# A change to a kernel

A Trainium2 kernel in Tile for eight cores. Each change is traced through the code before it is run; then its result is given, and at the end why.

## The inputs

From the reference program:

~~~python
kernel_name = 'mk_seq_postln_d1_jaxref_r4_5ff36b'
~~~

The reference program's inputs, by name, type and shape, before any split over the cores:

~~~text
L0_attn_x: bfloat16 [8, 512, 256]
L0_attn_W_disp: bfloat16 [256, 256]
L0_attn_W_val: bfloat16 [256, 256]
L0_attn_rel_pos_emb: bfloat16 [64, 16]
L0_attn_strain_fused_w: bfloat16 [32, 16]
L0_attn_strain_fused_b: bfloat16 [32]
L0_attn_pos_proj_w: bfloat16 [16, 16]
L0_attn_bond_out_w: bfloat16 [1, 16]
L0_attn_damage_out_w: bfloat16 [1, 16]
L0_attn_damage_out_b: bfloat16 [1]
L0_attn_c_proj_w: bfloat16 [256, 256]
L0_ffn_W1: bfloat16 [1024, 256]
L0_ffn_b1: bfloat16 [1024]
L0_ffn_W2: bfloat16 [256, 1024]
L0_ffn_b2: bfloat16 [256]
~~~

## The kernel

This version passes the check below.

~~~python
import concourse.bass as bass
from concourse import mybir
A = mybir.ActivationFunctionType
O = mybir.AluOpType
X = mybir.AxisListType.X
ENG = mybir.EngineType
F32 = mybir.dt.float32
BF = mybir.dt.bfloat16
T = 512
PAD = 64
TP = T + PAD
DG = 16
CHUNKS = [(0, 256, 4), (256, 128, 8), (384, 128, 8)]
EPS = 1e-5
T0 = 6.0
LAT = 0.13
RINGS = {"psu": 2, "lb": 1, "ld": 1, "misc": 2, "U": 3, "V": 2, "t_": 2, "L": 1, "E": 1, "H": 1, "WT": 1, "at": 2}
def input_shard_spec():
    return {"L0_attn_x": (("core_a", "core_b", "hbm"), None, None)}
def view(ap, off, dims):
    return bass.AP(ap.tensor, ap.offset + off, [list(ap.ap[0])] + [list(d) for d in dims])
class Node:
    def __init__(self, eng, cost, fn, deps, pri, after, alloc, use):
        self.eng, self.cost, self.fn, self.pri, self.after = eng, cost, fn, pri, after
        self.deps = [d for d in deps if d is not None]
        self.alloc = alloc
        self.users = {a: [self] for a in alloc}
        self.end = None
        for tag, owner in use:
            owner.users[tag].append(self)
            self.deps.append(owner)
class Plan:
    def __init__(self):
        self.nodes = []
        self.fill = self.last = None
    def add(self, eng, cost, fn, deps=(), pri=0.0, after=0.0, alloc=(), use=()):
        n = Node(eng, cost, fn, deps, pri, after, alloc, use)
        self.nodes.append(n)
        return n
    def emit(self, free):
        rings = {t: [] for t in RINGS}
        todo = {}
        for n in self.nodes:
            todo.setdefault(n.eng, []).append(n)
        left = len(self.nodes)
        while left:
            best = None
            for eng, ns in todo.items():
                cand = []
                for n in ns:
                    t = max(n.after, free[eng])
                    ok = True
                    for d in n.deps:
                        if d.end is None:
                            ok = False
                            break
                        t = max(t, d.end + (LAT if d.eng != eng else 0.06))
                    if not ok:
                        continue
                    for tag in n.alloc:
                        ring = rings[tag]
                        if len(ring) >= RINGS[tag]:
                            for u in ring[-RINGS[tag]].users[tag]:
                                if u.end is None:
                                    ok = False
                                    break
                                t = max(t, u.end + (LAT if u.eng != eng else 0))
                        if not ok:
                            break
                    if ok:
                        cand.append((t, n))
                if not cand:
                    continue
                t0 = min(c[0] for c in cand)
                t, n = min((c for c in cand if c[0] <= t0 + 0.15), key=lambda c: (c[1].pri, c[0]))
                if best is None or t < best[0]:
                    best = (t, n)
            t, n = best
            gap = t - free[n.eng]
            if n.eng == "PE" and gap > 0.3 and self.fill is not None and self.last.end is not None:
                self.fill(int(gap * 0.75 / 0.11))
            n.fn()
            n.end = t + n.cost
            free[n.eng] = n.end
            for tag in n.alloc:
                rings[tag].append(n)
            todo[n.eng].remove(n)
            left -= 1
        return max(free.values())
def kernel(tc, ins, outs):
    nc = tc.nc
    with (
        tc.sbuf_pool(name="const", bufs=1) as cp,
        tc.sbuf_pool(name="work", bufs=2) as wp,
        tc.psum_pool(name="pu", bufs=2) as pu,
        tc.psum_pool(name="pl", bufs=1) as pl,
        tc.psum_pool(name="pm", bufs=2) as pm,
        tc.manual_schedule(engines={ENG.PE, ENG.Activation, ENG.DVE, ENG.Pool}),
    ):
        body(tc, nc, ins, outs[0], cp, wp, pu, pl, pm)
def body(tc, nc, ins, out, cp, wp, pu, pl, pm):
    x_d = ins["L0_attn_x"]
    NC = len(CHUNKS)
    plan = Plan()
    PE, ACT, DVE, POOL, SP = "PE", "ACT", "DVE", "POOL", "SP"
    def misc(shape, dt, name):
        return pm.tile(shape, dt, name=name, tag="misc")
    warm = cp.tile([1, 2], F32, name="warm")
    nc.vector.memset(warm[:], 0.0)
    fill = cp.tile([128, 512], BF, name="fill")
    nc.vector.memset(fill[:], 0.0)
    xn = cp.tile([128, 4, 256], BF, name="xn")
    xr = x_d[0].rearrange("(a p) c -> p a c", p=128)
    wf = cp.tile([32, 16], BF, name="wf")
    wd = cp.tile([128, 2, 256], BF, name="wd")
    rel = cp.tile([64, 16], BF, name="rel")
    pw = cp.tile([16, 16], BF, name="pw")
    vec = cp.tile([128, 5], BF, name="vec")
    sb = ins["L0_attn_strain_fused_b"][:]
    db = ins["L0_attn_damage_out_b"][:]
    wb_ = ins["L0_attn_bond_out_w"][0]
    wd_ = ins["L0_attn_damage_out_w"][0]
    nc.scalar.dma_start(out=wd[:], in_=ins["L0_attn_W_disp"].rearrange("(g p) c -> p g c", p=128))
    nc.sync.dma_start(out=wf[:], in_=ins["L0_attn_strain_fused_w"][:, :])
    nc.sync.dma_start(out=xn[:, 0:2, :], in_=xr[:, 0:2, :])
    nc.scalar.activation(warm[:, 0:1], warm[:, 0:1], A.Gelu)
    for j in (1, 0):
        nc.sync.dma_start(out=vec[:, j : j + 1], in_=bass.AP(sb.tensor, sb.offset + 16 * j, [[0, 8], [1, 16], [1, 1]]))
    nc.sync.dma_start(out=rel[:], in_=ins["L0_attn_rel_pos_emb"][:, :])
    nc.sync.dma_start(out=pw[:], in_=ins["L0_attn_pos_proj_w"][:, :])
    for j, t in ((2, wb_), (3, wd_)):
        nc.sync.dma_start(out=vec[:, j : j + 1], in_=bass.AP(t.tensor, t.offset, [[0, 8], [1, 16], [1, 1]]))
    nc.sync.dma_start(out=vec[:, 4:5], in_=bass.AP(db.tensor, db.offset, [[0, 128], [1, 1]]))
    nc.sync.dma_start(out=xn[:, 2:4, :], in_=xr[:, 2:4, :])
    wv = cp.tile([128, 2, 256], BF, name="wv")
    nc.sync.dma_start(out=wv[:], in_=ins["L0_attn_W_val"].rearrange("(g p) c -> p g c", p=128))
    w1 = cp.tile([128, 8, 256], BF, name="w1")
    nc.sync.dma_start(out=w1[:], in_=ins["L0_ffn_W1"].rearrange("(a p) c -> p a c", p=128))
    w2 = cp.tile([128, 2, 1024], BF, name="w2")
    nc.sync.dma_start(out=w2[:], in_=ins["L0_ffn_W2"].rearrange("(a p) f -> p a f", p=128))
    cw = cp.tile([128, 2, 256], BF, name="cw")
    nc.sync.dma_start(out=cw[:], in_=ins["L0_attn_c_proj_w"].rearrange("(g p) c -> p g c", p=128))
    b1r = cp.tile([4, 2, 128], BF, name="b1r")
    nc.sync.dma_start(out=b1r[:], in_=ins["L0_ffn_b1"].rearrange("(b a c) -> a b c", a=4, b=2))
    b2r = cp.tile([1, 256], BF, name="b2r")
    nc.sync.dma_start(out=b2r[:], in_=ins["L0_ffn_b2"].rearrange("(a c) -> a c", a=1))
    ident = cp.tile([128, 128], BF, name="ident")
    nc.gpsimd.memset(ident[:], 1.0)
    hm = cp.tile([128, 8], BF, name="hm")
    nc.gpsimd.memset(hm[:], 1.0)
    nc.gpsimd.affine_select(ident[:], ident[:], [[-1, 128]], O.is_equal, 0.0, base=0, channel_multiplier=1)
    nc.gpsimd.affine_select(hm[:], hm[:], [[-16, 8]], O.is_ge, 0.0, base=0, channel_multiplier=1)
    nc.gpsimd.affine_select(hm[:], hm[:], [[16, 8]], O.is_ge, 0.0, base=15, channel_multiplier=-1)
    nident = cp.tile([128, 128], BF, name="nident")
    nc.gpsimd.memset(nident[:], -1.0)
    nc.gpsimd.affine_select(nident[:], nident[:], [[-1, 128]], O.is_equal, 0.0, base=0, channel_multiplier=1)
    xT = cp.tile([128, 2, TP], BF, name="xT")
    Pb = cp.tile([128, 2, TP], BF, name="Pb")
    Pd = cp.tile([128, 2, TP], BF, name="Pd")
    Pe = cp.tile([128, 2, T], BF, name="Pe")
    nc.vector.memset(Pb[:, :, 0:PAD], 0.0)
    nc.vector.memset(Pd[:, :, 0:PAD], 0.0)
    WO = cp.tile([128, 2, 4, 32], BF, name="WO")
    nc.vector.memset(WO[:], 0.0)
    onec = cp.tile([128, 1], BF, name="onec")
    nc.vector.memset(onec[:], 1.0)
    ones1 = cp.tile([1, 128], BF, name="ones1")
    nc.vector.memset(ones1[:], 1.0)
    ind4 = ident[0:4, 0:4]
    mhalf = cp.tile([128, 1], F32, name="mhalf")
    nc.vector.memset(mhalf[:], -0.5)
    onf = cp.tile([128, 128], F32, name="onf")
    nc.vector.memset(onf[:], 1.0)
    def filler(cnt, n=256):
        for _ in range(cnt):
            nc.tensor.matmul(idle[0][:, 0:n], fill[:, 0:128], fill[:, 0:n], start=True, stop=True)
    idle = [pl.tile([128, 512], F32, name="ld", tag="ld")]
    filler(6)
    wfr = cp.tile([32, 8, 16], BF, name="wfr")
    nc.vector.tensor_copy(wfr[:], view(wf[:], 0, [[0, 8], [1, 16]]))
    pf = misc([128, 32], F32, "pf")
    nc.tensor.matmul(pf[:], wfr[:].rearrange("p a b -> p (a b)"), ident[0:32, 0:32], start=True, stop=True)
    bd = cp.tile([128, 2, 8, 16], BF, name="bd")
    for ty in (1, 0):
        nc.vector.tensor_tensor(
            bd[:, ty], view(pf[:], ty * 16, [[0, 8], [1, 16]]), view(hm[:], 0, [[1, 8], [0, 16]]), O.mult
        )
    WcT = cp.tile([128, 2, 2, 2, 128], BF, name="WcT")
    def combine_pe(ty, ct):
        ps = misc([128, 2, 128], F32, "psw")
        for g in range(2):
            nc.tensor.matmul(
                ps[:, g], wd[:, g, ct * 128 : (ct + 1) * 128], bd[:, ty].rearrange("p b c -> p (b c)"),
                start=True, stop=True,
            )
        return ps
    def combine_out(ty, ct, ps, copy):
        copy(WcT[:, ty, ct], ps[:])
    vecf = cp.tile([128, 5], F32, name="vecf")
    def turn_x_pe(a0, ct):
        ps = misc([128, 256], BF, "psx")
        for a in range(2):
            nc.tensor.transpose(ps[:, a * 128 : (a + 1) * 128], xn[:, a0 + a, ct * 128 : (ct + 1) * 128], ident[:])
        return ps
    def turn_x_out(a0, ct, ps, copy):
        copy(xT[:, ct, PAD + a0 * 128 : PAD + a0 * 128 + 256], ps[:])
    def project_pe(a0, ty, g):
        c0 = PAD + a0 * 128
        ps = misc([128, 256], F32, "psp")
        for ct in range(2):
            nc.tensor.matmul(ps[:], WcT[:, ty, ct, g], xT[:, ct, c0 : c0 + 256], start=ct == 0, stop=ct == 1)
        return ps
    def project_out(a0, ty, g, ps, copy):
        c0 = PAD + a0 * 128
        copy((Pd if ty else Pb)[:, g, c0 : c0 + 256], ps[:])
    def project_bias(a0):
        c0 = PAD + a0 * 128
        nc.vector.tensor_scalar(
            Pe[:, :, a0 * 128 : a0 * 128 + 256], Pd[:, :, c0 : c0 + 256], vecf[:, 1:2], None, O.subtract
        )
    two = (nc.scalar.copy, nc.vector.tensor_copy)
    pss = [combine_pe(1, ct) for ct in range(2)]
    for ct in range(2):
        combine_out(1, ct, pss[ct], two[ct])
    pss = [turn_x_pe(0, ct) for ct in range(2)]
    for ct in range(2):
        turn_x_out(0, ct, pss[ct], two[1 - ct])
    nc.vector.tensor_copy(vecf[:, 1:2], vec[:, 1:2])
    pss = [project_pe(0, 1, g) for g in range(2)]
    for g in range(2):
        project_out(0, 1, g, pss[g], two[g])
    project_bias(0)
    idr = cp.tile([16, 8, 16], BF, name="idr")
    relT = cp.tile([16, 64], BF, name="relT")
    pwT = cp.tile([16, 128], BF, name="pwT")
    pos = cp.tile([128, 64], F32, name="pos")
    def rel_pe():
        ps = misc([16, 64], BF, "psr")
        nc.tensor.transpose(ps[:], rel[:], ident[0:64, 0:64])
        return ps
    def rel_out(ps):
        nc.vector.tensor_copy(relT[:], ps[:])
    def pw_pe():
        ps = misc([16, 128], F32, "psr2")
        nc.tensor.matmul(ps[:], pw[:], idr[:].rearrange("p a b -> p (a b)"), start=True, stop=True)
        return ps
    def pw_out(ps):
        nc.vector.tensor_copy(pwT[:], ps[:])
    def pos_pe():
        ps = misc([128, 64], F32, "psr3")
        nc.tensor.matmul(ps[:], pwT[:], relT[:], start=True, stop=True)
        return ps
    def pos_out(ps):
        nc.vector.tensor_copy(vecf[:, 0:1], vec[:, 0:1])
        nc.vector.tensor_scalar(pos[:], ps[:], vecf[:, 0:1], None, O.add)
    g0b = cp.tile([128, 1], F32, name="g0b")
    g0d = cp.tile([128, 1], F32, name="g0d")
    hbd = cp.tile([128, 1], F32, name="hbd")
    Gb = [cp.tile([128, DG, 2, 256], BF, name=f"Gb{i}") for i in range(2)]
    Gd = [cp.tile([128, DG, 2, 256], BF, name=f"Gd{i}") for i in range(2)]
    for i in range(2):
        for u in range(4):
            d0 = 16 * i + 4 * u
            if d0:
                for G in (Gb, Gd):
                    nc.gpsimd.memset(G[i][:, 4 * u : 4 * u + 4, :, 0:d0], 0.0)
    mW = cp.tile([2, 2, 16], BF, name="mW")
    nc.gpsimd.memset(mW[:], 0.0)
    nc.gpsimd.affine_select(mW[:], mW[:], [[-1, 2], [0, 16]], O.not_equal, 1.0, base=0, channel_multiplier=1)
    mR = wp.tile([2, 64, 32], BF, name="mR", tag="WT", bufs=1)
    Zs = {}
    for w in sorted({n // 8 for _, n, _ in CHUNKS}):
        Zs[w] = cp.tile([128, w * (w + 64)], BF, name=f"Z{w}")
    VP = [cp.tile([96, 8, 256], BF, name=f"VP{i}") for i in range(2)]
    vt = cp.tile([128, 4, 256], BF, name="vt")
    Sel = cp.tile([128, 8, 2, 128], BF, name="Sel")
    pmask = cp.tile([128, 2], F32, name="pmask")
    def edge_mask():
        nc.gpsimd.memset(mR[:], 0.0)
        nc.gpsimd.affine_select(mR[:], mR[:], [[-1, 64], [1, 32]], O.is_ge, -1e30, base=0, channel_multiplier=32)
    def clear_z(w):
        nc.gpsimd.memset(Zs[w][:], 0.0)
    def make_sel():
        nc.gpsimd.memset(VP[0][0:64, 0:2], 0.0)
        nc.gpsimd.memset(Sel[:], 1.0)
        nc.gpsimd.affine_select(
            Sel[:], Sel[:], [[-16, 8], [-8, 2], [-1, 8], [0, 16]], O.is_equal, 0.0, base=0, channel_multiplier=1
        )
    def small_vectors():
        nc.vector.tensor_copy(vecf[:, 2:5], vec[:, 2:5])
        nc.vector.tensor_scalar(hbd[:], vecf[:, 4:5], 0.5, None, O.mult)
        for ty in range(2):
            nc.vector.tensor_scalar(
                view(WO[:], ty * 128, [[40, 4], [1, 8]]), view(hm[:], 0, [[0, 4], [1, 8]]),
                vecf[:, 2 + ty : 3 + ty], None, O.mult,
            )
        nc.vector.tensor_reduce(pmask[:], view(hm[:], 0, [[1, 2], [2, 4]]), X, O.add)
    def pair(cost_pe, fpe, cost_dve, fdve, deps=(), pri=0.0, after=0.0):
        box = []
        a = plan.add(PE, cost_pe, lambda: box.append(fpe()), deps, pri, after, alloc=["misc"])
        return plan.add(DVE, cost_dve, lambda: fdve(box[0]), (), pri, use=[("misc", a)])
    n_idr = plan.add(DVE, 0.1, lambda: nc.vector.tensor_copy(idr[:], view(ident[0:16, :], 0, [[0, 8], [1, 16]])),
                     pri=0)
    n_comb = [
        pair(0.25, lambda ct=ct: combine_pe(0, ct), 0.33, lambda ps, ct=ct: combine_out(0, ct, ps, nc.vector.tensor_copy),
             pri=T0 - 4)
        for ct in range(2)
    ]
    n_rel = pair(0.2, rel_pe, 0.1, rel_out, pri=T0 - 3.8)
    n_pw = pair(0.2, pw_pe, 0.2, pw_out, [n_idr], T0 - 3.6)
    n_pos = [pair(0.2, pos_pe, 0.3, pos_out, [n_rel, n_pw], T0 - 3)]
    n_pos += [
        pair(0.45, lambda g=g: project_pe(0, 0, g), 0.33, lambda ps, g=g: project_out(0, 0, g, ps, nc.vector.tensor_copy),
             n_comb, T0 - 3.2)
        for g in range(2)
    ]
    n_small = plan.add(DVE, 0.6, small_vectors, pri=T0 + 6, after=6.0)
    n_mask = plan.add(POOL, 4.2, edge_mask, pri=T0 + 2)
    n_sel = plan.add(POOL, 5.0, make_sel, pri=T0 + 30)
    n_clear = {w: plan.add(POOL, 2.0, lambda w=w: clear_z(w), pri=T0 + 28) for w in Zs}
    xdone = [
        pair(0.25, lambda ct=ct: turn_x_pe(2, ct), 0.2,
             lambda ps, ct=ct: turn_x_out(2, ct, ps, nc.vector.tensor_copy), pri=T0 + 8, after=T0 + 2)
        for ct in range(2)
    ]
    pdone = [
        pair(0.3, lambda ty=ty, g=g: project_pe(2, ty, g), 0.33,
             lambda ps, ty=ty, g=g: project_out(2, ty, g, ps, nc.vector.tensor_copy), xdone, T0 + 18)
        for ty in range(2) for g in range(2)
    ]
    pdone.append(plan.add(DVE, 0.22, lambda: project_bias(2), pdone, T0 + 20))
    wvT = cp.tile([128, 2, 256], BF, name="wvT")
    cwT = cp.tile([128, 2, 2, 256], BF, name="cwT")
    def turn_w(src, ct):
        ps = misc([128, 256], BF, "pst")
        for g in range(2):
            nc.tensor.transpose(ps[:, g * 128 : (g + 1) * 128], src[:, g, ct * 128 : (ct + 1) * 128], ident[:])
        return ps
    def cw_out(ps, ct):
        for e in range(2):
            nc.vector.tensor_scalar(cwT[:, ct, e], ps[:], pmask[:, e : e + 1], None, O.mult)
    n_wv = [
        pair(0.25, lambda ct=ct: turn_w(wv, ct), 0.2, lambda ps, ct=ct: nc.vector.tensor_copy(wvT[:, ct], ps[:]),
             pri=T0 + 18, after=T0 + 4)
        for ct in range(2)
    ]
    n_cw = [
        pair(0.25, lambda ct=ct: turn_w(cw, ct), 0.7, lambda ps, ct=ct: cw_out(ps, ct), [n_small], T0 + 40, T0 + 6)
        for ct in range(2)
    ]
    def values_pe(a):
        ps = misc([128, 256], F32, "psv")
        for ct in range(2):
            nc.tensor.matmul(
                ps[:], xT[:, ct, PAD + a * 128 : PAD + a * 128 + 128], wvT[:, ct], start=ct == 0, stop=ct == 1
            )
        return ps
    n_val = [
        pair(0.3, lambda a=a: values_pe(a), 0.35, lambda ps, a=a: nc.vector.tensor_copy(vt[:, a], ps[:]),
             n_wv + (xdone if a >= 2 else []), T0 + 22)
        for a in range(4)
    ]
    def windows(ci):
        t0, n, _ = CHUNKS[ci]
        w = n // 8
        for c in range(8):
            base = t0 + c * w - 64
            s0 = max(0, base)
            while s0 < base + w + 64:
                s1 = min(base + w + 64, (s0 // 128 + 1) * 128)
                p0 = s0 % 128
                nc.sync.dma_start(out=VP[ci % 2][s0 - base : s1 - base, c], in_=vt[p0 : p0 + s1 - s0, s0 // 128])
                s0 = s1
    ab = cp.tile([128, 2], F32, name="ab")
    th = cp.tile([128, 2], F32, name="th")
    nth = cp.tile([128, 2], F32, name="nth")
    W1T = cp.tile([128, 2, 1024], BF, name="W1T")
    W2T = cp.tile([128, 8, 256], BF, name="W2T")
    def magnitude(j, i):
        w = (w1, w2)[j]
        nc.vector.tensor_reduce(
            ab4[:, j, i : i + 1], w[:].rearrange("p a c -> p (a c)")[:, i * 512 : (i + 1) * 512], X, O.add,
            apply_absolute_value=True,
        )
    ab4 = cp.tile([128, 2, 4], F32, name="ab4")
    def thresholds_pe():
        ps = misc([128, 2], F32, "psab")
        nc.tensor.matmul(ps[:], onf[:], ab[:], start=True, stop=True)
        return ps
    def thresholds_out(ps):
        nc.vector.tensor_scalar(th[:], ps[:], 1.0 / (1024 * 256), 1e-8, O.mult, O.max)
        nc.vector.tensor_scalar(th[:], th[:], 0.5, None, O.mult)
        nc.vector.tensor_scalar(nth[:], th[:], -1.0, None, O.mult)
    Q = {}
    def quantize(j, step):
        w = (w1, w2)[j][:].rearrange("p a c -> p (a c)")
        if step == 0:
            Q["a"] = wp.tile([128, 2048], BF, name="qa", tag="E", bufs=1)
            Q["b"] = wp.tile([128, 2048], BF, name="qb", tag="H", bufs=1)
            nc.vector.tensor_scalar(Q["a"][:], w, th[:, j : j + 1], None, O.is_gt)
        elif step == 1:
            nc.vector.tensor_scalar(Q["b"][:], w, nth[:, j : j + 1], None, O.is_lt)
        else:
            nc.vector.tensor_tensor(w, Q["a"][:], Q["b"][:], O.subtract)
    mags = [
        plan.add(DVE, 0.6, lambda j=j, i=i: magnitude(j, i), pri=T0 + 6 + 1.5 * (4 * j + i), after=T0 + 3 + 2 * j)
        for j in range(2) for i in range(4)
    ]
    n_ab = plan.add(DVE, 0.1, lambda: nc.vector.tensor_reduce(ab[:], ab4[:], X, O.add), mags, T0 + 18)
    n_th = pair(0.3, thresholds_pe, 0.4, thresholds_out, [n_ab], T0 + 18)
    n_q = []
    for j in range(2):
        q0 = plan.add(DVE, 0.75, lambda j=j: quantize(j, 0), [n_th] + n_q[-1:], T0 + 26, alloc=["E", "H"])
        q1 = plan.add(DVE, 0.75, lambda j=j: quantize(j, 1), [], T0 + 26, use=[("H", q0)])
        n_q.append(plan.add(DVE, 1.2, lambda j=j: quantize(j, 2), [q1], T0 + 26, use=[("E", q0), ("H", q0)]))
    def turn_w1(ct, f4):
        ps = misc([128, 512], BF, "pst")
        for f in range(4):
            nc.tensor.transpose(ps[:, f * 128 : (f + 1) * 128], w1[:, f4 * 4 + f, ct * 128 : (ct + 1) * 128], ident[:])
        return ps
    def turn_w2(f2):
        ps = misc([128, 2, 256], BF, "pst")
        for f in range(2):
            for dt_ in range(2):
                ft = f2 * 2 + f
                nc.tensor.transpose(ps[:, f, dt_ * 128 : (dt_ + 1) * 128], w2[:, dt_, ft * 128 : (ft + 1) * 128], ident[:])
        return ps
    n_w1 = [
        pair(0.5, lambda ct=ct, f4=f4: turn_w1(ct, f4), 0.35,
             lambda ps, ct=ct, f4=f4: nc.vector.tensor_copy(W1T[:, ct, f4 * 512 : (f4 + 1) * 512], ps[:]),
             [n_q[0]], T0 + 50)
        for ct in range(2) for f4 in range(2)
    ]
    n_w2 = [
        pair(0.5, lambda f2=f2: turn_w2(f2), 0.35,
             lambda ps, f2=f2: nc.vector.tensor_copy(W2T[:, f2 * 2 : f2 * 2 + 2], ps[:]), [n_q[1]], T0 + 60)
        for f2 in range(4)
    ]
    units = [(ci, j, u) for ci, (t0, n, du) in enumerate(CHUNKS) for j in range(64 // DG) for u in range(DG // du)]
    Us, Ls, PMs, S = {}, {}, {}, {}
    due = T0
    wait_g = {}
    seg_nodes = {}
    gelu_nodes = {}
    every = cp.tile([128, 8, 4, 256], BF, name="every")
    def add_unit(ci, j, u):
        nonlocal due
        t0, n, du = CHUNKS[ci]
        k0 = du * u
        d0 = j * DG + k0
        lo = max(0, d0 - t0)
        m = n - lo
        c0 = PAD + t0 + lo
        f = 1 if d0 == 0 else 0
        kd = 256 // n
        nv = du // (2 * kd)
        gb = Gb[j % 2][:, :, :, 0:n]
        gd = Gd[j % 2][:, :, :, 0:n]
        frac = m / n
        key = (ci, j, u)
        start = key == units[0]
        pdeps = pdone if t0 >= 256 else []
        bdeps = pdone if t0 >= 256 else n_pos[1:]
        gdeps = wait_g.get(j % 2, [])
        def bond_sub():
            U = Us[key] = wp.tile([128, du, 2, n], BF, name="U", bufs=3)
            nc.vector.tensor_tensor(
                U[:, f:, :, lo:n],
                view(Pb[:], c0 - d0 - f, [[-1, du - f], [TP, 2], [1, m]]),
                view(Pb[:], c0, [[0, du - f], [TP, 2], [1, m]]),
                O.subtract,
            )
        def bond_add():
            U = Us[key]
            for k in range(f, du):
                d = d0 + k
                nc.vector.tensor_scalar(U[:, k, :, lo:n], U[:, k, :, lo:n], pos[:, 63 - d : 64 - d], None, O.add)
        def bond_act():
            U = Us.pop(key)
            nc.scalar.activation(gb[:, k0 + f : k0 + du, :, lo:n], U[:, f:, :, lo:n], A.Gelu)
            if start:
                nc.scalar.activation(g0b[:], pos[:, 63:64], A.Gelu)
        b1 = plan.add(DVE, 0.07 + 1.07 * frac, bond_sub, bdeps, due - 4, alloc=["U"])
        b2 = plan.add(DVE, du * (0.06 + n * frac / 1930), bond_add, n_pos[:1], due - 4, use=[("U", b1)])
        deps = list(gdeps)
        mine = []
        box = {}
        def dmg_pe(v):
            ps = box[v] = pu.tile([128, 2, kd, 2, n], F32, name="psu")
            fv = f if v == 0 else 0
            for neg in range(2):
                for b in range(2):
                    d = d0 + (2 * v + b) * kd
                    fb = fv if b == 0 else 0
                    if fb == kd:
                        continue
                    rhs = (
                        view(Pe[:], c0 - PAD, [[0, kd - fb], [T, 2], [1, m]]) if neg
                        else view(Pd[:], c0 - d - fb, [[-1, kd - fb], [TP, 2], [1, m]])
                    )
                    nc.tensor.matmul(
                        ps[:, b, fb:, :, lo:n], (nident if neg else ident)[:], rhs, start=neg == 0, stop=neg == 1
                    )
        def dmg_act(v):
            ps = box.pop(v)
            fv = f if v == 0 else 0
            pv = ps[:].rearrange("p b k g t -> p (b k) g t")
            ka = k0 + 2 * v * kd
            nc.scalar.activation(gd[:, ka + fv : ka + 2 * kd, :, lo:n], pv[:, fv:, :, lo:n], A.Gelu)
            if start and v == 0:
                nc.scalar.activation(g0d[:], vecf[:, 1:2], A.Gelu)
        pooled = len(gelu_nodes) >= 2
        kv = nv * kd
        def pool_sub():
            V = box["V"] = wp.tile([128, kv, 2, n], BF, name="V")
            d = d0 + du - kv
            nc.gpsimd.tensor_tensor(
                V[:, :, :, lo:n],
                view(Pd[:], c0 - d, [[-1, kv], [TP, 2], [1, m]]),
                view(Pe[:], c0 - PAD, [[0, kv], [T, 2], [1, m]]),
                O.subtract,
            )
        def pool_act():
            nc.scalar.activation(gd[:, k0 + du - kv : k0 + du, :, lo:n], box.pop("V")[:, :, :, lo:n], A.Gelu)
        acts = []
        for v in range(nv // 2 if pooled else nv):
            p = plan.add(PE, 1.06 * frac, lambda v=v: dmg_pe(v), pdeps, due - 2 + 0.9 * v, alloc=["psu"])
            a = plan.add(ACT, 0.05 + 0.855 * frac, lambda v=v: dmg_act(v), deps, due + 0.9 * v - (1 if start else 0),
                         use=[("psu", p)])
            acts.append(a)
        if pooled:
            p = plan.add(POOL, 0.06 + 1.96 * frac, pool_sub, pdeps, due - 4, alloc=["V"])
            acts.append(plan.add(ACT, 0.09 + 0.855 * frac, pool_act, deps, due + 0.9, use=[("V", p)]))
        a = plan.add(ACT, 0.09 + 1.71 * frac, bond_act, deps + [b2], due + 1, use=[("U", b1)])
        acts.append(a)
        gz = S.get("g0")
        if f:
            for G, g0, d in ((gd, g0d, acts[0]), (gb, g0b, acts[-1])):
                acts.append(plan.add(
                    POOL, 0.6, lambda G=G, g0=g0: nc.gpsimd.tensor_copy(G[:, 0], view(g0[:], 0, [[0, 2], [0, n]])),
                    [d] if start else gdeps + [gz], due - 30,
                ))
        if start:
            S["g0"] = acts[nv]
        gelu_nodes[key] = acts
        due += 0.2 + 3.43 * frac
    acc = {}
    def add_contract(ci, j, lo, hi, si, deps):
        t0, n, du = CHUNKS[ci]
        w = n // 8
        nd = hi - lo
        gb = Gb[j % 2][:, :, :, 0:n]
        gd = Gd[j % 2][:, :, :, 0:n]
        edge = t0 == 0
        box = {}
        def con(ty):
            G = (gb, gd)[ty]
            dst = box[ty] = pl.tile([128, nd, w], F32, name=("lb", "ld")[ty], tag=("lb", "ld")[ty])
            masked = edge and ty == 0
            if masked:
                nc.tensor.matmul(
                    dst[0:32], mW[:].rearrange("p a b -> p (a b)"), mR[:, j * DG + lo : j * DG + hi, :],
                    start=True, stop=False, tile_position=(0, 0),
                )
            for k in range(4):
                for q in range(4):
                    e, g = k // 2, k % 2
                    c = 2 * q + e
                    nc.tensor.matmul(
                        dst[32 * q : 32 * q + 32], WO[:, ty, k], G[:, lo:hi, g, c * w : (c + 1) * w],
                        start=k == 0 and not (masked and q == 0), stop=k == 3, tile_position=(0, 32 * q),
                    )
        def tanh():
            box["t"] = wp.tile([128, nd, w], F32, name="t_", bufs=2)
            nc.scalar.activation(box["t"][:], box[1][:], A.Tanh, bias=hbd[:], scale=0.5)
        def stt():
            if si == 0:
                Ls[ci] = wp.tile([128, 64, w], F32, name="L", bufs=1)
                PMs[ci] = wp.tile([128, 5, w], F32, name="PM")
            L = Ls[ci][:, j * DG + lo : j * DG + hi, :]
            nc.vector.scalar_tensor_tensor(L, box["t"][:], -5.0, box[0][:], O.mult, O.add)
        def pmax():
            L = Ls[ci][:, j * DG + lo : j * DG + hi, :]
            nc.vector.tensor_reduce(PMs[ci][:, si], L.rearrange("p d i -> p i d"), X, O.max)
        cost = 0.27 * 4 * nd * w / 512
        deps = deps + [n_small] + S.get("con", [])
        c1 = plan.add(PE, cost, lambda: con(1), deps, due, alloc=["ld"])
        c0 = plan.add(PE, cost, lambda: con(0), deps + ([n_mask] if edge else []), due + 0.1, alloc=["lb"])
        S["con"] = [c1, c0]
        t = plan.add(ACT, 0.15 + nd * w / 1150, tanh, [], due - 8, alloc=["t_"], use=[("ld", c1)])
        if si == 0:
            s = plan.add(DVE, 0.07 + nd * w / 950, stt, [], due, alloc=["L"], use=[("lb", c0), ("t_", t)])
            S["L", ci] = s
        else:
            s = plan.add(DVE, 0.07 + nd * w / 950, stt, [], due, use=[("lb", c0), ("t_", t), ("L", S["L", ci])])
        m = plan.add(DVE, 0.07 + nd * w / 950, pmax, [s], due, use=[("L", S["L", ci])])
        seg_nodes.setdefault(ci, []).append(m)
        return [c1, c0]
    def open_collective(ci):
        t0, n, _ = CHUNKS[ci]
        a0, nt = t0 // 128, n // 128
        dst = every[:, :, a0 : a0 + nt, :].rearrange("p r a c -> p r (a c)")
        ctx = tc.collective(replica_groups=[list(range(8))], shared_outs=[dst], sems=1)
        S["cc"] = (ctx, ctx.__enter__(), dst)
    def add_norm(src, dst, pe, base, deps=()):
        box = {}
        def stats():
            stt = wp.tile([128, 6], F32, name="stt", bufs=4)
            nc.vector.bn_stats(stt[:], src())
            mv = box["mv"] = wp.tile([128, 2], F32, name="mv", bufs=4)
            nc.vector.bn_aggr(mv[:], stt[:])
            va = box["va"] = wp.tile([128, 1], F32, name="va", bufs=4)
            nc.vector.tensor_scalar(va[:], mv[:, 1:2], EPS, None, O.add)
        def root():
            rs = box["rs"] = wp.tile([128, 1], F32, name="rs", bufs=4)
            nc.gpsimd.tensor_tensor(rs[:], box["va"][:], mhalf[:], O.pow)
        def apply():
            nc.vector.tensor_scalar(dst(), src(), box["mv"][:, 0:1], box["rs"][:], O.subtract, O.mult)
        s = plan.add(DVE, 0.73, stats, deps, base, use=[("misc", pe)])
        r = plan.add(POOL, 0.52, root, [s], base)
        return plan.add(DVE, 0.45, apply, [r], base, use=[("misc", pe)])
    prev_pv = {}
    def add_attend(ci):
        t0, n, _ = CHUNKS[ci]
        w = n // 8
        nt = n // 128
        ctile = 128 // w
        kk = w + 64
        last = ci == NC - 1
        base = due - 20
        Z, vp = Zs[w], VP[ci % 2]
        Zv = Z[:].rearrange("p (i s) -> p i s", s=kk)
        B = {}
        halves = 2 if last else 1
        hw = w // halves
        def peak():
            B["mx"] = wp.tile([128, w], F32, name="mx")
            ns = len(seg_nodes[ci])
            nc.vector.tensor_reduce(B["mx"][:], PMs[ci][:, 0:ns].rearrange("p j i -> p i j"), X, O.max)
        def shift(h):
            if h == 0:
                B["E"] = wp.tile([128, 64, w], BF, name="E", bufs=1)
            sl = slice(h * hw, (h + 1) * hw)
            (nc.vector if last else nc.gpsimd).tensor_tensor(
                B["E"][:, :, sl], Ls[ci][:, :, sl], view(B["mx"][:], h * hw, [[0, 64], [1, hw]]), O.subtract
            )
        def expo(h):
            nc.scalar.activation(
                view(Z[:], 64 + h * hw * (kk + 1), [[-1, 64], [kk + 1, hw]]), B["E"][:, :, h * hw : (h + 1) * hw], A.Exp
            )
            if h == halves - 1:
                nc.scalar.activation(warm[:, 0:1], warm[:, 1:2], A.Gelu)
        pk = plan.add(DVE, 0.15, peak, seg_nodes[ci], base)
        eng, rate = (DVE, 930) if last else (POOL, 510)
        sh, ex = [], []
        for h in range(halves):
            if h == 0:
                s = plan.add(eng, 0.1 + 64 * hw / rate, lambda: shift(0), [pk], base, alloc=["E"], use=[("L", S["L", ci])])
            else:
                s = plan.add(eng, 0.1 + 64 * hw / rate, lambda h=h: shift(h), [pk, sh[0]], base, use=[("E", sh[0]), ("L", S["L", ci])])
            sh.append(s)
        for h in range(halves):
            deps = [sh[h], n_clear[w]]
            ex.append(plan.add(
                ACT, 0.1 + 64 * hw / 1150 + (1.4 if h == 0 else 0) + (1.4 if h == halves - 1 else 0),
                lambda h=h: expo(h), deps, base, use=[("E", sh[0])],
            ))
        wt_owner = None
        turned = []
        def turn_pe(b):
            if b == 0:
                B["WT"] = wp.tile([kk, w, 128], BF, name="WT", bufs=1)
            ps = B["tp", b] = misc([128, 8, 128], BF, "psz")
            for i in range(8):
                nc.tensor.transpose(ps[0:kk, i], Zv[:, b * 8 + i], ident[:])
        def turn_out(b):
            nc.vector.tensor_copy(B["WT"][:, b * 8 : b * 8 + 8], B.pop(("tp", b))[0:kk])
        for b in range(w // 8):
            e = ex[b * 8 // hw]
            if b == 0:
                p = wt_owner = plan.add(PE, 0.55, lambda: turn_pe(0), [e, n_mask], base, alloc=["WT", "misc"])
            else:
                p = plan.add(PE, 0.55, lambda b=b: turn_pe(b), [e], base, alloc=["misc"], use=[("WT", wt_owner)])
            turned.append(plan.add(DVE, 0.62, lambda b=b: turn_out(b), [], base, use=[("misc", p), ("WT", wt_owner)]))
        def sums():
            B["SM"] = misc([128, w], F32, "SM")
            for i in range(w):
                nc.tensor.matmul(B["SM"][:, i : i + 1], B["WT"][:, i], onec[0:kk], start=True, stop=True)
        def recip():
            B["rc"] = wp.tile([128, w], BF, name="rc")
            with nc.allow_low_precision(reason="row scale, multiplied into a bf16 product"):
                nc.vector.reciprocal(B["rc"][:], B.pop("SM")[:])
        sm = plan.add(PE, 0.03 * w, sums, turned, base + 0.1, alloc=["misc"], use=[("WT", wt_owner)])
        rc = plan.add(DVE, 0.17, recip, [], base, use=[("misc", sm)])
        proj_done = []
        x1s = B["x1"] = []
        norm1 = []
        x1t_done = []
        def weigh(tt, ft):
            AT = B["AT", tt, ft] = misc([128, 2, 128], F32, "AT")
            for cl in range(ctile):
                c = tt * ctile + cl
                for q in range(4):
                    hp = ft * 4 + q
                    nc.tensor.matmul(
                        AT[32 * q : 32 * q + 32, :, cl * w : (cl + 1) * w], vp[0:kk, c, hp * 32 : hp * 32 + 32],
                        view(B["WT"][:], c * 16 + 2 * hp, [[1, 2], [128, w]]),
                        start=True, stop=True, tile_position=(0, 32 * q),
                    )
        def spread(tt):
            RT = B["RT", tt] = misc([128, 2, 128], F32, "RT")
            for ft in range(2):
                for cl in range(ctile):
                    nc.tensor.matmul(
                        RT[:, ft, cl * w : (cl + 1) * w], Sel[:, tt * ctile + cl, ft], B["rc"][:], start=True, stop=True
                    )
        def spread_out(tt):
            rr = B["rr", tt] = wp.tile([128, 2, 128], F32, name="rr")
            (nc.scalar.copy if last else nc.vector.tensor_copy)(rr[:], B.pop(("RT", tt))[:])
        def scale(tt, ft):
            if ft == 0:
                B["at", tt] = wp.tile([128, 2, 2, 128], BF, name="at")
            nc.vector.tensor_tensor(
                B["at", tt][:, ft], B.pop(("AT", tt, ft))[:], view(B["rr", tt][:], 128 * ft, [[0, 2], [1, 128]]), O.mult
            )
        def proj_x(tt):
            ps = B["psy", tt] = misc([128, 256], F32, "psy")
            nc.tensor.matmul(ps[:], ident[:], xn[:, t0 // 128 + tt], start=True, stop=False)
        def proj(tt):
            at = B["at", tt]
            for ft in range(2):
                for e in range(2):
                    nc.tensor.matmul(
                        B["psy", tt][:], at[:, ft, e], cwT[:, ft, e], start=False, stop=ft == 1 and e == 1
                    )
        def x1_tile(tt):
            if tt == 0:
                B["x1"] = wp.tile([128, nt, 256], BF, name="x1")
                B["x1T"] = wp.tile([128, 2, n], BF, name="x1T")
            return B["x1"][:, tt]
        def x1_turn(tt):
            ps = B["pt", tt] = misc([128, 256], BF, "psx1")
            for ct in range(2):
                nc.tensor.transpose(ps[:, ct * 128 : (ct + 1) * 128], B["x1"][:, tt, ct * 128 : (ct + 1) * 128], ident[:])
        def x1_turn_out(tt):
            nc.vector.tensor_copy(
                B["x1T"][:, :, tt * 128 : (tt + 1) * 128], B.pop(("pt", tt))[:].rearrange("p (a b) -> p a b", a=2)
            )
        win = S["win", ci]
        pvs = []
        sc_prev = prev_pv.get("scale", [])
        for tt in range(nt):
            b = base + tt * 0.5
            rt = plan.add(PE, 0.03 * 2 * ctile + 0.1, lambda tt=tt: spread(tt), [rc, n_sel], b, alloc=["misc"])
            ro = plan.add(ACT if last else DVE, 0.33, lambda tt=tt: spread_out(tt), [], b, use=[("misc", rt)])
            av = plan.add(PE, 0.03 * 4 * ctile, lambda tt=tt: weigh(tt, 0), [win, ro] + turned + sc_prev, b,
                          alloc=["misc"], use=[("WT", wt_owner)])
            sc = plan.add(DVE, 0.34, lambda tt=tt: scale(tt, 0), [ro], b, alloc=["at"], use=[("misc", av)])
            av1 = plan.add(PE, 0.03 * 4 * ctile, lambda tt=tt: weigh(tt, 1), [av], b, alloc=["misc"],
                           use=[("WT", wt_owner)])
            sc1 = plan.add(DVE, 0.34, lambda tt=tt: scale(tt, 1), [ro], b, use=[("at", sc), ("misc", av1)])
            sc_prev = [sc1]
            pvs += [av, av1]
            px = plan.add(PE, 0.15, lambda tt=tt: proj_x(tt), [av1 if last else sc1], b, alloc=["misc"])
            py = px
            pj = plan.add(PE, 0.6, lambda tt=tt: proj(tt), n_cw, b, use=[("at", sc), ("at", sc), ("misc", px)])
            pj.deps.append(sc1)
            norm1.append(pj)
            nrm = add_norm(lambda tt=tt: B["psy", tt][:], lambda tt=tt: x1_tile(tt), py, b, norm1[-2:])
            norm1.append(nrm)
            xt = plan.add(PE, 0.25, lambda tt=tt: x1_turn(tt), [nrm], b, alloc=["misc"])
            x1t_done.append(plan.add(DVE, 0.2, lambda tt=tt: x1_turn_out(tt), [], b, use=[("misc", xt)]))
        prev_pv["scale"] = sc_prev
        prev_pv[ci] = pvs
        nf = 4
        def ffn1_bias(f0):
            ps = B["ph", f0] = pu.tile([128, nf, n], F32, name="psh", tag="psu")
            if f0 == 0:
                B["H"] = wp.tile([128, 8, n], BF, name="H", bufs=1)
            fb = 512 // n
            for f in range(0, nf, fb):
                nc.tensor.matmul(
                    ps[:, f : f + fb], b1r[:, f0 // 4], view(ind4, f, [[1, fb], [0, n]]), start=True, stop=False
                )
        def ffn1(f0):
            ps = B["ph", f0]
            for f in range(nf):
                fs = slice((f0 + f) * 128, (f0 + f + 1) * 128)
                for ct in range(2):
                    nc.tensor.matmul(
                        ps[:, f], W1T[:, ct, fs], B["x1T"][:, ct], start=False, stop=ct == 1 and (f + 1) * n % 512 == 0
                    )
        def ffn1_act(f0):
            nc.scalar.activation(B["H"][:, f0 : f0 + nf], B.pop(("ph", f0))[:], A.Gelu)
        def ffn2_bias(tt):
            ps = B["pso", tt] = misc([128, 256], F32, "pso")
            nc.tensor.matmul(ps[:], ones1[:, 0:128], b2r[:], start=True, stop=False)
            nc.tensor.matmul(ps[:], ident[:], B["x1"][:, tt], start=False, stop=False)
        def ffn2(tt):
            for f in range(8):
                nc.tensor.matmul(
                    B["pso", tt][:], B["H"][:, f, tt * 128 : (tt + 1) * 128], W2T[:, f], start=False, stop=f == 7
                )
        def y_tile(tt):
            if tt == 0:
                B["y"] = wp.tile([128, nt, 256], BF, name="y")
            return B["y"][:, tt]
        hs = []
        h_owner = None
        for f0 in range(0, 8, nf):
            b = base + 2 + 0.1 * f0
            pc = 1.2 if n == 256 else 0.9
            early = [turned[-1]] if last else x1t_done + n_w1
            if f0 == 0:
                p = h_owner = plan.add(PE, pc / 2, lambda: ffn1_bias(0), early, b, alloc=["psu", "H"])
            else:
                p = plan.add(PE, pc / 2, lambda f0=f0: ffn1_bias(f0), early, b, alloc=["psu"], use=[("H", h_owner)])
            q = plan.add(PE, pc, lambda f0=f0: ffn1(f0), x1t_done + n_w1, b, use=[("psu", p)])
            hs.append(plan.add(ACT, 0.06 + nf * n / 1180, lambda f0=f0: ffn1_act(f0), [q], base,
                               use=[("psu", p), ("H", h_owner)]))
        ys = []
        for tt in range(nt):
            b = base + 3 + tt * 0.5
            p = plan.add(PE, 0.25, lambda tt=tt: ffn2_bias(tt), x1t_done if last else hs + n_w2, b, alloc=["misc"])
            q = plan.add(PE, 1.0, lambda tt=tt: ffn2(tt), hs + n_w2, b, use=[("misc", p), ("H", h_owner)])
            ys.append(q)
            ys.append(add_norm(lambda tt=tt: B["pso", tt][:], lambda tt=tt: y_tile(tt), p, b, ys[-2:]))
        def send():
            ctx, cc, dst = S.pop("cc")
            recv = cc.sems[0]
            inc = cc.remote_dma_broadcast_einops(
                dst, B["y"][:].rearrange("p a c -> p (a c)"), remote_sem=recv, repeat="R p f -> S p R f"
            )
            cc.wait_inc(recv, inc, acquire=[dst])
            ctx.__exit__(None, None, None)
            if not last:
                open_collective(ci + 1)
            for tt in range(nt):
                a = t0 // 128 + tt
                nc.sync.dma_start(
                    out=out[:, a * 128 : a * 128 + 128, :].rearrange("r p c -> p r c"), in_=every[:, :, a, :]
                )
        plan.add(POOL, 0.5, send, ys + prev_pv.get("send", []), base + 5)
        prev_pv["send"] = [plan.nodes[-1]]
    open_collective(0)
    for ci, (t0, n, du) in enumerate(CHUNKS):
        last = ci == NC - 1
        deps = n_val + prev_pv.get(ci - 2, [])
        if ci == 0:
            deps = deps + [n_sel]
        S["win", ci] = plan.add(SP, 8.0, lambda ci=ci: windows(ci), deps, due)
        si = 0
        for j in range(64 // DG):
            cons = []
            nu = DG // du
            for u in range(nu):
                add_unit(ci, j, u)
                fine = last and j == 3
                if fine or u == nu - 1:
                    us = [u] if fine else range(nu)
                    lo = du * u if fine else 0
                    deps = [a for uu in us for a in gelu_nodes[ci, j, uu]]
                    cons += add_contract(ci, j, lo, du * (u + 1), si, deps)
                    si += 1
            wait_g[j % 2] = cons
        add_attend(ci)
    def keep_warm(cnt):
        if not S.get("idle"):
            S["idle"] = True
            idle[0] = pl.tile([128, 512], F32, name="ld", tag="ld")
        filler(cnt)
    plan.fill, plan.last = keep_warm, S["con"][0]
    plan.emit({PE: T0 - 1.5, ACT: T0 - 0.2, DVE: T0 - 0.3, POOL: T0 - 2, SP: T0})
~~~

## The check

Each version is built for the chip and then run in the instruction-level simulator with its race detector on. The run must end, and the outputs must be finite and agree with the reference within bounds. A version can fail by a data race, a semaphore race, a deadlock, NaN or inf, wrong values, a read of memory that it has not written, or a refusal by the build. The simulator fills memory that was never written with NaN and refuses most reads of bytes that still belong to an earlier tile. Tile gives a tile its slot at its first write; tiles of one tag take their slots in the order in which the code first writes them, while other ready work may be reordered; a deadlock over slots is found when the kernel is built.

## Change 1, to the kernel above

~~~diff
--- before.py
+++ after.py
@@ -314,6 +314,9 @@
              n_comb, T0 - 3.2)
         for g in range(2)
     ]
+    posr = cp.tile([128, 64, 32], BF, name="posr")
+    n_posr = plan.add(POOL, 2.0, lambda: nc.gpsimd.tensor_copy(posr[:], view(pos[:], 63, [[-1, 64], [0, 32]])),
+                      n_pos[:1], T0 + 35)
     n_small = plan.add(DVE, 0.6, small_vectors, pri=T0 + 6, after=6.0)
     n_mask = plan.add(POOL, 4.2, edge_mask, pri=T0 + 2)
     n_sel = plan.add(POOL, 5.0, make_sel, pri=T0 + 30)
@@ -472,6 +475,11 @@
             )
         def bond_add():
             U = Us[key]
+            if n == 128:
+                uv = view(U[:], 2 * n * f, [[2 * n, du - f], [32, 2 * n // 32], [1, 32]])
+                pv = view(posr[:], 32 * (d0 + f), [[32, du - f], [0, 2 * n // 32], [1, 32]])
+                nc.vector.tensor_tensor(uv, uv, pv, O.add)
+                return
             for k in range(f, du):
                 d = d0 + k
                 nc.vector.tensor_scalar(U[:, k, :, lo:n], U[:, k, :, lo:n], pos[:, 63 - d : 64 - d], None, O.add)
@@ -481,7 +489,7 @@
             if start:
                 nc.scalar.activation(g0b[:], pos[:, 63:64], A.Gelu)
         b1 = plan.add(DVE, 0.07 + 1.07 * frac, bond_sub, bdeps, due - 4, alloc=["U"])
-        b2 = plan.add(DVE, du * (0.06 + n * frac / 1930), bond_add, n_pos[:1], due - 4, use=[("U", b1)])
+        b2 = plan.add(DVE, 1.14 if n == 128 else du * (0.13 + 2 * n * frac / 3840), bond_add, n_pos[:1] if n == 256 else [n_posr], due - 4, use=[("U", b1)])
         deps = list(gdeps)
         mine = []
         box = {}
~~~

### Trace

1. Hunks.
 - Hunk one adds const tile `posr` [128, 64, 32] BF and POOL node `n_posr`, cost 2.0, dep `n_pos[:1]`, priority T0+35. It copies from `pos` reversed.
 - Hunk two gives `bond_add` a branch for `n == 128`: one DVE `tensor_tensor`, in place on `U`, instead of the `tensor_scalar` loop.
 - Hunk three changes node `b2`'s cost and dependency. No PSUM bank, pool tag or hand-written semaphore changes.

2. Is `posr` filled as it is read? `view(pos[:], 63, [[-1, 64], [0, 32]])` makes row d equal pos column 63-d: row 0 takes 63, row 31 takes 32, row 63 takes 0. The old loop used `pos[:, 63 - d : 64 - d]`, the same column. The read starts at element 32*(d0+f), stepping 32 per k, so entry k reads row d0+k. The last unit, j=3 and u=1, has d0=56 and reads rows 56 to 63, ending at element 2047 of 2048. No overrun.

3. Does the `U` view match the old region? For n=128, du=8 and the row is 8*2*128 = 2048 elements. Unit j=0, u=0 has f=1: offset 256, counts 7, 8, 32, ending at 256+1792 = 2048. A middle unit, d0=24, has f=0 and covers 2048. Each k holds 8 runs of 32, which is exactly both g halves. The step-0 middle dimension of `pv` repeats one position value over them.

4. The branch drops `lo`. Could it touch unwritten columns? Chunks with n=128 start at 256 and 384, while d0 is at most 56, so `lo = max(0, d0 - t0)` is 0 and m=128. `bond_sub` has written `U[:, f:, :, lo:n]`, the whole region; k=0 is skipped by f in both. Chunk 0 has n=256 and keeps the loop with its `lo`.

5. Operand rules. All three operands are SBUF, bf16, partition 0, with three free dimensions, the same rank as `bond_sub`'s operands; the Trainium skill describes three 3-D patterns for this layout. Input and output overlap exactly, element on element, and the skill's VectorE page gives tensor_tensor no 2-port mode, so no half is written ahead of its read. The POOL copy reads F32 SBUF and writes BF SBUF, with no PSUM operand.

6. Who orders the accesses? `pos_out` writes `pos` on DVE; `n_pos[0]` is that node, and `n_posr` depends on it. `b2` takes `[n_posr]` when n is 128, so `n.fn()` writes `posr` in code before the first read, and Tile derives the Pool-to-DVE semaphore. `bond_act` still waits on `b2`. `start` in chunk 0 reads `pos`, whose dependency `n_pos[:1]` is retained.

7. Can the new POOL node strand a ring? Three chunk-1 subs might hold all `U` slots while `n_posr` waits. `n_posr` allocates no slot and its dependency chain is early setup work, so it stays a POOL candidate and must be chosen eventually. `emit` calls a node only after its deps and the old slot users have an `end`, so the four in-order queues follow one topological order. A late `n_posr` costs time only.

8. Space. In bytes per partition, the earlier const tiles total 146656: the four G tiles 65536, `every` 16384, VP 8192, both Z 8704, the remainder 47840. `posr` adds 4096, giving 150752. Work: WT 8192, U 12288, V 4096, t_ 4096, L 8192, PM 1280, E 4096, H 4096, norm scratch 512, mx 256, rc 128, and rr, at, x1, x1T, y 2048 each, for 57472. The sum is 208224 against about 208 KiB (about 212,800), leaving about 4,600. It fits, though narrowly; any unseen small reservation would have to exceed that.

9. Values. Position terms are now rounded to bf16 before the add, a relative error of at most about 2^-8. `U` was already bf16 before and after the add, and `relT` and `pwT` are bf16, so the extra error is comparable to the existing rounding. The d=0 value in chunks 1 and 2 still comes from `g0b`, unrounded. No builder accumulation check is evident for a plain add; `bond_sub` is also a bf16 elementwise result, not a reduction.

10. Weighing. No certain fault was found. Remaining risks are the margin of about 4,600 bytes and the bf16 bias. The riskiest new access is the DVE read of `posr` written by Pool, closed by `n_pos[:1] if n == 256 else [n_posr]`, which puts the write first in code so that Tile can order it. The forecast is a pass.

Verdict before the run: it passes the check (chance of passing: 88 in 100).

### Result

The version passed the check.

## Why change 1 passed

A near version read memory that it had not written, or went out of bounds:

~~~text
concourse.bass_interp.WorkerFailure: Worker process crashed during simulation: 1 (exit code 1), 2 (exit code 1), 3 (exit code 1), 4 (exit code 1), 5 (exit code 1), 6 (exit code 1), 7 (exit code 1), 8 (exit code 1)
Worker 1 raised RuntimeError: Attempt to read data for sbuf tensor U_833 (id: 108) accessed memory that's potentially conflicting with
- U_350 (line 469, id: 69)
- U_402 (line 469, id: 73)
- U_520 (line 469, 
~~~

From that version to this one:

~~~diff
--- before.py
+++ after.py
@@ -477,6 +477,7 @@
             U = Us[key]
             if n == 128:
-                uv = view(U[:], 0, [[2 * n, du], [32, 2 * n // 32], [1, 32]])
-                nc.vector.tensor_tensor(uv, uv, view(posr[:], 32 * d0, [[32, du], [0, 2 * n // 32], [1, 32]]), O.add)
+                uv = view(U[:], 2 * n * f, [[2 * n, du - f], [32, 2 * n // 32], [1, 32]])
+                pv = view(posr[:], 32 * (d0 + f), [[32, du - f], [0, 2 * n // 32], [1, 32]])
+                nc.vector.tensor_tensor(uv, uv, pv, O.add)
                 return
             for k in range(f, du):
~~~

The easiest place to break was the first unit of each chunk with `n == 128`. There `f = 1 if d0 == 0 else 0` gives 1, and `bond_sub` writes only `U[:, f:, :, lo:n]`, leaving row k=0 of the slot unwritten. The new add reads `U` as well as writing it.

The line that keeps it right is `uv = view(U[:], 2 * n * f, [[2 * n, du - f], [32, 2 * n // 32], [1, 32]])`. With n=128 and du=8 it starts at element 256 and takes 7 rows of 256, ending at 2048: the rows just written. `pv` starts at `32 * (d0 + f)`, so the position rows shift too. `bond_act` also reads only `U[:, f:, :, lo:n]`. `lo` is 0, since d0 is at most 56 and t0 is 256 or 384.

The near version read from offset 0 over `du` rows. Its message says reading `U_833` touched memory potentially conflicting with `U_350`, `U_402` and `U_520`, earlier tiles of the ring. `U_833` is likely a d0=0 tile; the message does not name the unit. The rule is the checker's: it refuses most reads of bytes that still belong to an earlier tile. On a chip that row's sum is never used (not run).

The trace in hindsight. Step 3 decided it: offset 256, counts 7, 8, 32, end 2048, with "k=0 is skipped by f in both" in step 4. Recounted: const 146656, `posr` 4096, work 57472, sum 208224, leaving about 4,600 below about 212,800. Step 10 named the `posr` read as riskiest; the near run broke on the `U` read instead, which step 3 had already closed. The result settles the doubts of steps 8 and 9: the build found space, and the bf16 position terms stay within bounds in the simulator.

To carry over. When a per-row loop becomes one in-place operation over a tile, check that its offset and count start at the first row the producer wrote, in the unit that skips a row, and that the second operand shifts with it.
